# Down projection recast as a seven-product block scheme, with the Hadamard fold of its weights rescheduled through DRAM in the first block

A Trainium2 kernel in Tile, reviewed for correctness before it was run.

## The reference

~~~python
import numpy as np
import jax
import jax.numpy as jnp
def _softmax(x, axis=-1):
    return jax.nn.softmax(x, axis=axis)
def _gelu(x):
    return jax.nn.gelu(x, approximate=True)
def _silu(x):
    return jax.nn.silu(x)
def _sigmoid(x):
    return jax.nn.sigmoid(x)
def _layernorm(x, axis=-1, eps=1e-05):
    m = jnp.mean(x, axis=axis, keepdims=True)
    v = jnp.var(x, axis=axis, keepdims=True)
    return (x - m) / jnp.sqrt(v + eps)
def _scatter_add(tgt, idx, src, axis=0):
    return tgt.at[idx].add(src)
def _segment_sum(src, seg, n):
    return jax.ops.segment_sum(src, seg, n)
kernel_name = 'mk_prb_d1_jaxref_r4_c24616'
def setup_inputs(seed: int=0):
    np.random.seed(seed)
    _w = jnp.asarray
    def _L0_attn_setup():
        import jax, jax.numpy as jnp
        import numpy as np
        from functools import partial
        B, T, C = (4, 512, 512)
        H = C
        LAYER_IDX, TOTAL_LAYERS = (12, 24)
        def wkv_v4(k, v, w, u):
            w_eff = -jnp.exp(w)
            kT = jnp.swapaxes(k, 0, 1)
            vT = jnp.swapaxes(v, 0, 1)
            Bn, Hn = (k.shape[0], k.shape[2])
            aa = jnp.zeros((Bn, Hn), k.dtype)
            bb = jnp.zeros((Bn, Hn), k.dtype)
            pp = jnp.full((Bn, Hn), -1e+38, k.dtype)
            def step(carry, kv_t):
                aa, bb, pp = carry
                kt, vt = kv_t
                ww = u + kt
                p = jnp.maximum(pp, ww)
                e1 = jnp.exp(pp - p)
                e2 = jnp.exp(ww - p)
                y = (e1 * aa + e2 * vt) / (e1 * bb + e2)
                ww2 = w_eff + pp
                p2 = jnp.maximum(ww2, kt)
                e1b = jnp.exp(ww2 - p2)
                e2b = jnp.exp(kt - p2)
                return ((e1b * aa + e2b * vt, e1b * bb + e2b, p2), y)
            _, yT = jax.lax.scan(step, (aa, bb, pp), (kT, vT))
            return jnp.swapaxes(yT, 0, 1)
        key = jax.random.key(seed)
        ks = jax.random.split(key, 8)
        x = jax.random.normal(ks[0], (B, T, C), dtype=jnp.float32)
        li, tl = (float(LAYER_IDX), float(TOTAL_LAYERS))
        ar_c = jnp.arange(C, dtype=jnp.float32)
        mu_k = (ar_c / C) ** (1.0 - li / tl)
        mu_r = mu_k / 2.0
        mu_v = mu_k + 0.3 * li / (tl - 1.0)
        ar_h = jnp.arange(H, dtype=jnp.float32)
        wkv_w = -5.0 + 8.0 * (ar_h / (H - 1)) ** (0.7 + 1.3 * li / (tl - 1.0))
        wkv_u = 0.5 * ((jnp.arange(1, H + 1) % 3).astype(jnp.float32) - 1.0) + jnp.log(0.3)
        s = 1.0 / np.sqrt(C)
        Wr = jax.random.normal(ks[1], (H, C), jnp.float32) * s
        Wk = jax.random.normal(ks[2], (H, C), jnp.float32) * s
        Wv = jax.random.normal(ks[3], (H, C), jnp.float32) * s
        Wo = jax.random.normal(ks[4], (C, H), jnp.float32) * s
        return {'x': x, 'mu_r': mu_r, 'mu_k': mu_k, 'mu_v': mu_v, 'wkv_w': wkv_w, 'wkv_u': wkv_u, 'Wr': Wr, 'Wk': Wk, 'Wv': Wv, 'Wo': Wo}
    _L0_attn_in = _L0_attn_setup()
    def _L0_ffn_setup():
        import jax, jax.numpy as jnp
        import numpy as np
        B, S, D, H = (4, 512, 512, 2048)
        def fwht(x):
            orig_shape = x.shape
            n = orig_shape[-1]
            x = x.reshape(-1, n)
            h = 1
            while h < n:
                xb = x.reshape(-1, n // (2 * h), 2, h)
                a = xb[:, :, 0, :]
                b = xb[:, :, 1, :]
                x = jnp.stack([a + b, a - b], axis=2).reshape(-1, n)
                h *= 2
            scale = jnp.asarray(1.0 / np.sqrt(n), dtype=x.dtype)
            return (x * scale).reshape(orig_shape)
        key = jax.random.key(seed)
        kx, k1, k2, k3 = jax.random.split(key, 4)
        x = jax.random.normal(kx, (B, S, D), dtype=jnp.float32)
        W1 = jax.random.normal(k1, (H, D), dtype=jnp.float32) * (1.0 / np.sqrt(D))
        W2 = jax.random.normal(k2, (D, H), dtype=jnp.float32) * (1.0 / np.sqrt(H))
        W3 = jax.random.normal(k3, (H, D), dtype=jnp.float32) * (1.0 / np.sqrt(D))
        return {'x': x, 'W1': W1, 'W2': W2, 'W3': W3}
    _L0_ffn_in = _L0_ffn_setup()
    _d = {'L0_attn_x': _L0_attn_in['x'], 'L0_attn_mu_r': _L0_attn_in['mu_r'], 'L0_attn_mu_k': _L0_attn_in['mu_k'], 'L0_attn_mu_v': _L0_attn_in['mu_v'], 'L0_attn_wkv_w': _L0_attn_in['wkv_w'], 'L0_attn_wkv_u': _L0_attn_in['wkv_u'], 'L0_attn_Wr': _L0_attn_in['Wr'], 'L0_attn_Wk': _L0_attn_in['Wk'], 'L0_attn_Wv': _L0_attn_in['Wv'], 'L0_attn_Wo': _L0_attn_in['Wo'], 'L0_ffn_W1': _L0_ffn_in['W1'], 'L0_ffn_W2': _L0_ffn_in['W2'], 'L0_ffn_W3': _L0_ffn_in['W3']}
    _x0 = _d['L0_attn_x']
    _d['L0_attn_x'] = jax.random.normal(jax.random.fold_in(jax.random.key(seed), 1), (4, 2048, 512), dtype=_x0.dtype)
    del _x0
    return _d
def reference(L0_attn_x, L0_attn_mu_r, L0_attn_mu_k, L0_attn_mu_v, L0_attn_wkv_w, L0_attn_wkv_u, L0_attn_Wr, L0_attn_Wk, L0_attn_Wv, L0_attn_Wo, L0_ffn_W1, L0_ffn_W2, L0_ffn_W3):
    def _L0_attn_ref(x, mu_r, mu_k, mu_v, wkv_w, wkv_u, Wr, Wk, Wv, Wo):
        import jax, jax.numpy as jnp
        import numpy as np
        from functools import partial
        B, T, C = (4, 512, 512)
        H = C
        LAYER_IDX, TOTAL_LAYERS = (12, 24)
        def wkv_v4(k, v, w, u):
            w_eff = -jnp.exp(w)
            kT = jnp.swapaxes(k, 0, 1)
            vT = jnp.swapaxes(v, 0, 1)
            Bn, Hn = (k.shape[0], k.shape[2])
            aa = jnp.zeros((Bn, Hn), k.dtype)
            bb = jnp.zeros((Bn, Hn), k.dtype)
            pp = jnp.full((Bn, Hn), -1e+38, k.dtype)
            def step(carry, kv_t):
                aa, bb, pp = carry
                kt, vt = kv_t
                ww = u + kt
                p = jnp.maximum(pp, ww)
                e1 = jnp.exp(pp - p)
                e2 = jnp.exp(ww - p)
                y = (e1 * aa + e2 * vt) / (e1 * bb + e2)
                ww2 = w_eff + pp
                p2 = jnp.maximum(ww2, kt)
                e1b = jnp.exp(ww2 - p2)
                e2b = jnp.exp(kt - p2)
                return ((e1b * aa + e2b * vt, e1b * bb + e2b, p2), y)
            _, yT = jax.lax.scan(step, (aa, bb, pp), (kT, vT))
            return jnp.swapaxes(yT, 0, 1)
        shifted = jnp.pad(x, ((0, 0), (1, 0), (0, 0)))[:, :-1]
        xr = mu_r * x + (1.0 - mu_r) * shifted
        xk = mu_k * x + (1.0 - mu_k) * shifted
        xv = mu_v * x + (1.0 - mu_v) * shifted
        r = jnp.einsum('btc,hc->bth', xr, Wr)
        k = jnp.einsum('btc,hc->bth', xk, Wk)
        v = jnp.einsum('btc,hc->bth', xv, Wv)
        wkv = wkv_v4(k, v, wkv_w, wkv_u)
        return jnp.einsum('bth,ch->btc', jax.nn.sigmoid(r) * wkv, Wo)
    def _L0_ffn_ref(x, W1, W2, W3):
        import jax, jax.numpy as jnp
        import numpy as np
        B, S, D, H = (4, 512, 512, 2048)
        def fwht(x):
            orig_shape = x.shape
            n = orig_shape[-1]
            x = x.reshape(-1, n)
            h = 1
            while h < n:
                xb = x.reshape(-1, n // (2 * h), 2, h)
                a = xb[:, :, 0, :]
                b = xb[:, :, 1, :]
                x = jnp.stack([a + b, a - b], axis=2).reshape(-1, n)
                h *= 2
            scale = jnp.asarray(1.0 / np.sqrt(n), dtype=x.dtype)
            return (x * scale).reshape(orig_shape)
        up_gate = jnp.einsum('bsd,hd->bsh', x, W1)
        up_lin = jnp.einsum('bsd,hd->bsh', x, W3)
        hidden = jax.nn.silu(up_gate) * up_lin
        hidden = fwht(hidden)
        out = jnp.einsum('bsh,dh->bsd', hidden, W2)
        return out
    x = L0_attn_x
    xn = _layernorm(x, axis=-1)
    x = x + _L0_attn_ref(xn, L0_attn_mu_r, L0_attn_mu_k, L0_attn_mu_v, L0_attn_wkv_w, L0_attn_wkv_u, L0_attn_Wr, L0_attn_Wk, L0_attn_Wv, L0_attn_Wo) + _L0_ffn_ref(xn, L0_ffn_W1, L0_ffn_W2, L0_ffn_W3)
    return x
_drawn_inputs = setup_inputs
def setup_inputs(seed=0):
    import zlib
    import numpy as np
    out = dict(_drawn_inputs(seed))
    spreads = {}
    factors = {'L0_attn_mu_r': 3.509, 'L0_attn_wkv_u': 64.0}
    for name, (base, spread) in spreads.items():
        noise = np.random.default_rng([zlib.crc32(name.encode()), seed]).standard_normal(out[name].shape)
        drawn = base * np.exp(spread * noise) if base else spread * noise
        out[name] = jnp.asarray(drawn.astype(out[name].dtype))
    for name, factor in factors.items():
        out[name] = (out[name] * factor).astype(out[name].dtype)
    return out
~~~

## The kernel before

This version passed the check below.

~~~python
from contextlib import ExitStack
import concourse.bass as bass
import concourse.tile as tile
from concourse import mybir
from concourse.bass import ds, ts
from concourse._compat import with_exitstack
F32 = mybir.dt.float32
AF = mybir.ActivationFunctionType
ALU = mybir.AluOpType
PSUM = bass.MemoryType.PSUM
DRAM = bass.MemoryType.DRAM
P = 128
H = 512
TB = 2 * H
TP = TB // P
OFF = 4
EPS = 1e-5
PP0 = -1e38
class InOrder:
    def __init__(self, tc, engine):
        self.tc, self.engine = tc, engine
    def __getattr__(self, op):
        issue = getattr(self.engine, op)
        def ordered(*args, **kwargs):
            return self.tc.keep_in_program_order(issue(*args, **kwargs))
        return ordered
@with_exitstack
def tile_rwkv_attn_hadamard_ffn(
    ctx: ExitStack,
    tc: tile.TileContext,
    x: bass.AP,
    xT: bass.AP,
    vecs: bass.AP,
    wrT: bass.AP,
    wkT: bass.AP,
    wvT: bass.AP,
    woT: bass.AP,
    w1T: bass.AP,
    w2T: bass.AP,
    w3T: bass.AP,
    had: bass.AP,
    outT: bass.AP,
    n_batch: int,
):
    nc = tc.nc
    NT, C = x.shape
    F = w1T.shape[1]
    NB = C // P
    KH = NB // 2
    NF = F // P
    ND = NF + NB
    n_blocks = NT // TB
    per_batch = n_blocks // n_batch
    pe, dve, act, pool, sp = (InOrder(tc, e) for e in (nc.tensor, nc.vector, nc.scalar, nc.gpsimd, nc.sync))
    const = ctx.enter_context(tc.tile_pool(name="const", bufs=1))
    ring_a = ctx.enter_context(tc.tile_pool(name="ring_a", bufs=3))
    ring_b = ctx.enter_context(tc.tile_pool(name="ring_b", bufs=2))
    small = ctx.enter_context(tc.tile_pool(name="small", bufs=2))
    ps = ctx.enter_context(tc.tile_pool(name="ps", bufs=1, space=PSUM))
    dram = ctx.enter_context(tc.tile_pool(name="dram", bufs=1, space=DRAM))
    up_w = dram.tile([NF, P, 7, KH, P], F32, name="up_w")
    down_w = dram.tile([NB, P, NF, P], F32, name="down_w")
    stat_d = dram.tile([n_blocks, 2, TB], F32, name="stat_d")
    hid = const.tile([P, NF, TB], F32, name="hid")
    xnT = const.tile([P, NB, OFF + TB], F32, name="xnT")
    tf = const.tile([P, 4, KH, H], F32, name="tf")
    r_sb, k_sb, v_sb = (const.tile([P, NB, TB], F32, name=n) for n in ("r_sb", "k_sb", "v_sb"))
    sa, sb = (const.tile([P, OFF + TB], F32, name=n) for n in ("sa", "sb"))
    e1b, e1 = (const.tile([P, TB], F32, name=n) for n in ("e1b", "e1"))
    banks = [ps.tile([P, H], F32, name=f"bank{b}") for b in range(8)]
    turn = [0]
    def bank():
        turn[0] += 1
        return banks[(turn[0] - 1) % 8]
    x_tok = k_sb.rearrange("p b t -> p (b t)").rearrange("p (t c) -> p t c", c=C)
    spread = v_sb[:, 0:2, :]
    stage = [v_sb[:, 2 + s // 2, ts(s % 2, H)] for s in range(4)]
    mix_of = {1: tf.rearrange("p f k t -> p (f k t)").rearrange("p (b t) -> p b t", t=TB)}
    mix_of[2], mix_of[0] = hid[:, NF // 2 : NF // 2 + NB, :], hid[:, NF // 2 + NB : NF, :]
    vec = const.tile([P, 5, NB], F32, name="vec")
    omm = const.tile([P, 3, NB], F32, name="omm")
    weff = const.tile([P, NB], F32, name="weff")
    had_sb = const.tile([P, P], F32, name="had_sb")
    neg_half = const.tile([P, TP], F32, name="neg_half")
    carry = const.tile([P, NB, 3], F32, name="carry")
    def load_tokens(i):
        sp.dma_start(out=x_tok, in_=x[ds(i * TB, TB), :].rearrange("(p t) c -> p t c", p=P))
    def load_channels(i):
        sp.dma_start(out=xnT[:, :, OFF : OFF + TB], in_=xT[:, ds(i * TB, TB)].rearrange("(b p) t -> p b t", p=P))
    def statistics(i):
        st = small.tile([P, TP, nc.vector.BN_STATS_DIM], F32, tag="st", name=f"st_{i}")
        mv = small.tile([P, TP, nc.vector.BN_AGGR_DIM], F32, tag="mv", name=f"mv_{i}")
        rs = small.tile([P, 2, TP], F32, tag="rs", name=f"rs_{i}")
        for t in range(TP):
            dve.bn_stats(out=st[:, t, :], in_=x_tok[:, t, :])
        for t in range(TP):
            dve.bn_aggr(out=mv[:, t, :], in_=st[:, t, :])
        dve.tensor_scalar(rs[:, 0, :], mv[:, :, 1], EPS, None, ALU.add)
        pool.tensor_tensor(rs[:, 0, :], rs[:, 0, :], neg_half, ALU.pow)
        dve.scalar_tensor_tensor(rs[:, 1, :], mv[:, :, 0], -1.0, rs[:, 0, :], ALU.mult, ALU.mult)
        sp.dma_start(out=stat_d[i].rearrange("s (p t) -> p s t", p=P), in_=rs)
        sp.dma_start(out=spread, in_=stat_d[i].unsqueeze(0).to_broadcast([P, 2, TB]))
    def token_before(i):
        if i % per_batch == 0:
            dve.memset(xnT[:, :, OFF - 1 : OFF], 0.0)
        else:
            dve.tensor_copy(xnT[:, :, OFF - 1 : OFF], xnT[:, :, OFF + TB - 1 : OFF + TB])
    def normalize():
        for b in range(NB):
            eng = dve if b < KH else pool
            for s, op in ((0, ALU.mult), (1, ALU.add)):
                xb = xnT[:, b, OFF : OFF + TB]
                eng.tensor_tensor(xb, xb, spread[:, s, :], op)
    def mixed(kind):
        m = mix_of[kind]
        for b in range(NB):
            act.activation(m[:, b, :], xnT[:, b, OFF - 1 : OFF - 1 + TB], AF.Copy, scale=omm[:, kind, b : b + 1])
            dve.scalar_tensor_tensor(
                m[:, b, :], xnT[:, b, OFF : OFF + TB], vec[:, kind, b : b + 1], m[:, b, :], ALU.mult, ALU.add
            )
    def load_square(i, kind):
        t = ring_b.tile([P, NB, C], F32, tag="b", name=f"w_{i}_{kind}")
        sp.dma_start(out=t, in_=(wrT, wkT, wvT)[kind].rearrange("(b p) h -> p b h", p=P))
        return t
    def projected(kind, w, h, half):
        pt = bank()
        for b in range(NB):
            pe.matmul(
                pt, lhsT=w[:, b, ts(h, P)], rhs=mix_of[kind][:, b, ts(half, H)], start=(b == 0), stop=(b == NB - 1)
            )
        dst = (r_sb, k_sb, v_sb)[kind][:, h, ts(half, H)]
        if kind == 0:
            act.activation(dst, pt, AF.Tanh, scale=0.5)
        else:
            act.copy(dst, pt)
    def wkv(h):
        w_h, u_h = weff[:, h : h + 1], vec[:, 4, h : h + 1]
        r, k, v = r_sb[:, h, :], k_sb[:, h, :], v_sb[:, h, :]
        a0, a1, b0, b1 = sa[:, OFF - 1 : OFF - 1 + TB], sa[:, OFF : OFF + TB], sb[:, OFF - 1 : OFF - 1 + TB], sb[:, OFF : OFF + TB]
        first_a, first_b, last_a, last_b = a0[:, 0:1], b0[:, 0:1], a1[:, TB - 1 : TB], b1[:, TB - 1 : TB]
        tt, stt, scan, copy = dve.tensor_tensor, dve.scalar_tensor_tensor, dve.tensor_tensor_scan, dve.tensor_copy
        cy = [carry[:, h, n : n + 1] for n in range(3)]
        def exp(t):
            act.activation(t, t, AF.Exp)
        copy(first_a, cy[0])
        scan(a1, w_h.to_broadcast([P, TB]), k, first_a, ALU.add, ALU.max)
        tt(b1, k, a1, ALU.subtract)
        yield
        stt(e1b, a0, w_h, a1, ALU.add, ALU.subtract)
        stt(e1, k, u_h, a0, ALU.add, ALU.max)
        stt(k, k, u_h, e1, ALU.add, ALU.subtract)
        tt(e1, a0, e1, ALU.subtract)
        copy(cy[0], last_a)
        yield
        exp(b1)
        exp(e1b)
        yield
        copy(first_a, cy[1])
        tt(a1, b1, v, ALU.mult)
        scan(a1, e1b, a1, first_a, ALU.mult, ALU.add)
        copy(cy[1], last_a)
        yield
        exp(k)
        exp(e1)
        yield
        copy(first_b, cy[2])
        scan(b1, e1b, b1, first_b, ALU.mult, ALU.add)
        copy(cy[2], last_b)
        tt(v, k, v, ALU.mult)
        yield
        num, den = e1, e1b
        tt(den, e1, b0, ALU.mult)
        tt(den, den, k, ALU.add)
        dve.reciprocal(den[:, 0:H], den[:, 0:H])
        yield
        dve.reciprocal(den[:, H:TB], den[:, H:TB])
        yield
        tt(num, e1, a0, ALU.mult)
        tt(num, num, v, ALU.add)
        stt(r, r, 1.0, num, ALU.add, ALU.mult)
        stt(r, r, 0.5, den, ALU.mult, ALU.mult)
        yield
    def half_of(kh, half):
        return xnT[:, kh * KH : (kh + 1) * KH, OFF + half * H : OFF + (half + 1) * H]
    b11, b12, b21, b22 = half_of(0, 0), half_of(0, 1), half_of(1, 0), half_of(1, 1)
    t1, t2, t3, t4 = (tf[:, n] for n in range(4))
    def token_forms():
        sub = ALU.subtract
        pool.tensor_tensor(t1, b12, b11, sub)
        pool.tensor_tensor(t2, b22, t1, sub)
        pool.tensor_tensor(t3, b22, b12, sub)
        pool.tensor_tensor(t4, b21, t2, sub)
    def load_forms(i, j):
        t = ring_a.tile([P, 7, KH, P], F32, tag="a", name=f"up_{i}_{j}")
        if i:
            sp.dma_start(out=t, in_=up_w[j])
            return t
        for n, w, kh in ((0, w1T, 0), (1, w1T, 1), (6, w3T, 0), (3, w3T, 1)):
            src = w[kh * KH * P : (kh + 1) * KH * P, ts(j, P)]
            sp.dma_start(out=t[:, n], in_=src.rearrange("(b p) h -> p b h", p=P))
        sub = ALU.subtract
        pool.tensor_tensor(t[:, 4], t[:, 6], t[:, 3], ALU.add)
        pool.tensor_tensor(t[:, 5], t[:, 4], t[:, 0], sub)
        pool.tensor_tensor(t[:, 2], t[:, 1], t[:, 5], sub)
        pool.tensor_tensor(t[:, 6], t[:, 0], t[:, 6], sub)
        return t
    def up(i, j, w, tail, step):
        if i == 0:
            sp.dma_start(out=up_w[j], in_=w)
        def product(pt, form, right, start):
            for b in range(KH):
                pe.matmul(
                    pt, lhsT=w[:, form, b, :], rhs=right[:, b, :], start=start and b == 0, stop=b == KH - 1,
                    skip_group_check=True,
                )
        h0, h1 = hid[:, j, 0:H], hid[:, j, H:TB]
        s5 = small.tile([P, H], F32, tag="s5", name=f"s5_{i}_{j}")
        pa, pf, pb, pc, pd = (bank() for _ in range(5))
        product(pa, 0, b11, True)
        act.copy(pb, pa)
        product(pf, 4, t1, True)
        act.copy(s5, pf)
        product(pb, 5, t2, False)
        act.copy(pc, pb)
        for f in tail:
            f()
        product(pa, 1, b21, False)
        act.activation(h0, pa, AF.Tanh, scale=0.5)
        product(pb, 6, t3, False)
        act.copy(pd, pb)
        dve.scalar_tensor_tensor(h0, h0, 1.0, pa, ALU.add, ALU.mult)
        step()
        dve.tensor_tensor(pb, pb, s5, ALU.add)
        product(pc, 2, b22, False)
        dve.tensor_tensor(pc, pc, s5, ALU.add)
        product(pd, 3, t4, False)
        step()
        return (
            lambda: act.activation(h1, pc, AF.Tanh, scale=0.5),
            lambda: dve.tensor_tensor(h0, h0, pd, ALU.mult),
            lambda: dve.scalar_tensor_tensor(h1, h1, 1.0, pc, ALU.add, ALU.mult),
            lambda: dve.tensor_tensor(h1, h1, pb, ALU.mult),
        )
    def fold_hadamard():
        Q = C // 2
        area = hid[:, 0:5, :].rearrange("p a t -> p (a t)")[:, 0 : (NF + 2) * Q].rearrange("p (s q) -> p s q", q=Q)
        for q in range(2):
            sp.dma_start(out=area[:, 0:NF, :], in_=w2T[:, ts(q, Q)].rearrange("(j p) c -> p j c", p=P))
            cur, spare = list(range(NF)), [NF, NF + 1]
            s = 1
            while s < NF:
                for a in range(NF):
                    if a & s:
                        continue
                    b = a | s
                    d = spare.pop(0)
                    xa, xb = area[:, cur[a], :], area[:, cur[b], :]
                    dve.tensor_tensor(area[:, d, :], xa, xb, ALU.subtract)
                    dve.tensor_tensor(xa, xa, xb, ALU.add)
                    spare.append(cur[b])
                    cur[b] = d
                s *= 2
                yield
            for n in range(NF // 2 + 1):
                pair = area[:, 2 * n : 2 * n + 2, :].rearrange("p s q -> p (s q)")
                pt = bank()
                pe.matmul(pt, lhsT=had_sb, rhs=pair, start=True, stop=True)
                act.mul(pair, pt, 0.5 / float(F) ** 0.5)
            for j in range(NF):
                src = area[:, cur[j], :].rearrange("p (m c) -> p m c", c=P)
                sp.dma_start(out=down_w[2 * q : 2 * q + 2, :, j, :].rearrange("m p c -> p m c"), in_=src)
            yield
    def load_down(i, m):
        t = ring_b.tile([P, ND, P], F32, tag="b", name=f"dw_{i}_{m}")
        sp.dma_start(out=t[:, 0:NF, :], in_=down_w[m])
        sp.dma_start(out=t[:, NF:ND, :], in_=woT[:, ts(m, P)].rearrange("(b p) c -> p b c", p=P))
        return t
    def down(i, m, half, w):
        slot = 2 * (m % 2) + half
        res = stage[slot]
        sp.dma_start(out=res, in_=xT[ts(m, P), ds(i * TB + half * H, H)])
        pt = bank()
        for n in range(ND):
            right = hid[:, n, ts(half, H)] if n < NF else r_sb[:, n - NF, ts(half, H)]
            pe.matmul(pt, lhsT=w[:, n, :], rhs=right, start=(n == 0), stop=(n == ND - 1))
        dve.tensor_tensor(res, pt, res, ALU.add)
        sp.dma_start(out=outT[ts(m, P), ds(i * TB + half * H, H)], in_=res)
    load_tokens(0)
    load_channels(0)
    sp.dma_start(out=vec, in_=vecs.rearrange("p (v c) -> p v c", v=5))
    sp.dma_start(out=had_sb, in_=had)
    w_next = load_square(0, 1)
    pool.memset(neg_half, -0.5)
    statistics(0)
    dve.tensor_scalar(omm, vec[:, 0:3, :], -1.0, 1.0, ALU.mult, ALU.add)
    act.activation(weff, vec[:, 3, :], AF.Exp)
    dve.tensor_scalar(weff, weff, -1.0, None, ALU.mult)
    token_before(0)
    normalize()
    mixed(1)
    fold = fold_hadamard()
    for i in range(n_blocks):
        last = i + 1 == n_blocks
        if i % per_batch == 0:
            dve.memset(carry[:, :, 0:1], PP0)
            dve.memset(carry[:, :, 1:3], 0.0)
        pieces = (None for h in range(NB) for _ in wkv(h))
        def step():
            next(pieces, None)
        for kind, after in ((1, 2), (2, 0), (0, None)):
            w = w_next
            if after is not None:
                w_next = load_square(i, after)
                mixed(after)
            if kind == 2:
                token_forms()
            for n in range(2 * NB):
                projected(kind, w, n // 2, n % 2)
                if i == 0 and kind != 1 and n % 2:
                    next(fold, None)
                if i and kind == 2 and n in (2, 5):
                    step()
                if i and kind == 0 and n in (1, 4, 7):
                    step()
        for _ in fold:
            pass
        forms = [load_forms(i, 0), load_forms(i, 1)]
        tail = ()
        for j in range(NF):
            if j + 2 < NF:
                forms.append(load_forms(i, j + 2))
            if j == NF - 2:
                w_next = load_down(i, 0)
            tail = up(i, j, forms[j], tail, step)
        for f in tail:
            f()
        for _ in pieces:
            pass
        if not last:
            load_tokens(i + 1)
        for m in range(NB):
            w = w_next
            w_next = load_down(i, m + 1) if m + 1 < NB else None if last else load_square(i + 1, 1)
            for half in range(2):
                down(i, m, half, w)
                if last:
                    continue
                if (m, half) == (0, 0):
                    token_before(i + 1)
                    load_channels(i + 1)
                    statistics(i + 1)
                if (m, half) == (1, 1):
                    normalize()
                if (m, half) == (2, 1):
                    mixed(1)
def kernel(**inputs):
    import numpy as np
    import concourse.bacc as bacc
    from concourse.bass_utils import run_bass_kernel_spmd
    a = {n.split("_", 1)[1]: np.asarray(v) for n, v in inputs.items()}
    x = a["attn_x"]
    B, T, C = x.shape
    vecs = np.stack([a["attn_" + n] for n in ("mu_r", "mu_k", "mu_v", "wkv_w", "wkv_u")])
    vecs = vecs.reshape(5, C // P, P).transpose(2, 0, 1).reshape(P, 5 * (C // P))
    had = np.ones((1, 1), np.float32)
    while had.shape[0] < P:
        had = np.block([[had, had], [had, -had]])
    arrays = {
        "x": x.reshape(B * T, C),
        "xT": x.reshape(B * T, C).T,
        "vecs": vecs,
        "wrT": a["attn_Wr"].T,
        "wkT": a["attn_Wk"].T,
        "wvT": a["attn_Wv"].T,
        "woT": a["attn_Wo"].T,
        "w1T": a["ffn_W1"].T,
        "w2T": a["ffn_W2"].T,
        "w3T": a["ffn_W3"].T,
        "had": had,
    }
    arrays = {n: np.ascontiguousarray(v) for n, v in arrays.items()}
    nc = bacc.Bacc("TRN2", target_bir_lowering=False, num_devices=1)
    args = {
        n: nc.dram_tensor(n, v.shape, mybir.dt.from_np(v.dtype), kind="ExternalInput").ap() for n, v in arrays.items()
    }
    out = nc.dram_tensor("out", (C, B * T), F32, kind="ExternalOutput").ap()
    with tile.TileContext(nc) as tc:
        tile_rwkv_attn_hadamard_ffn(tc, **args, outT=out, n_batch=B)
    r = run_bass_kernel_spmd(nc, [arrays], core_ids=[0])
    return r.results[0]["out"].T.reshape(B, T, C)
~~~

## The change

The down projection, FFN and attention output together, is rewritten from a plain 20-step accumulation into the seven-product Winograd form that the up projection already uses, saving an eighth of its matmuls. The folded W2 goes to `fold_w`. `down_forms` then builds the seven weight combinations for each of ten row pairs into `down_w`, and `load_down` streams one form at a time. The Hadamard fold of the first block is spread over the projections and the first `up` steps, and the preparation of the next block's tokens runs between the seven products.

~~~diff
--- before.py
+++ after.py
@@ -47,9 +47,9 @@
     F = w1T.shape[1]
     NB = C // P
     KH = NB // 2
     NF = F // P
-    ND = NF + NB
+    NR = (NF + NB) // 2
     n_blocks = NT // TB
     per_batch = n_blocks // n_batch
     pe, dve, act, pool, sp = (InOrder(tc, e) for e in (nc.tensor, nc.vector, nc.scalar, nc.gpsimd, nc.sync))
     const = ctx.enter_context(tc.tile_pool(name="const", bufs=1))
@@ -58,9 +58,10 @@
     small = ctx.enter_context(tc.tile_pool(name="small", bufs=2))
     ps = ctx.enter_context(tc.tile_pool(name="ps", bufs=1, space=PSUM))
     dram = ctx.enter_context(tc.tile_pool(name="dram", bufs=1, space=DRAM))
     up_w = dram.tile([NF, P, 7, KH, P], F32, name="up_w")
-    down_w = dram.tile([NB, P, NF, P], F32, name="down_w")
+    fold_w = dram.tile([NF, P, C], F32, name="fold_w")
+    down_w = dram.tile([P, NR, 7, KH, P], F32, name="down_w")
     stat_d = dram.tile([n_blocks, 2, TB], F32, name="stat_d")
     hid = const.tile([P, NF, TB], F32, name="hid")
     xnT = const.tile([P, NB, OFF + TB], F32, name="xnT")
     tf = const.tile([P, 4, KH, H], F32, name="tf")
@@ -74,8 +75,10 @@
         return banks[(turn[0] - 1) % 8]
     x_tok = k_sb.rearrange("p b t -> p (b t)").rearrange("p (t c) -> p t c", c=C)
     spread = v_sb[:, 0:2, :]
     stage = [v_sb[:, 2 + s // 2, ts(s % 2, H)] for s in range(4)]
+    u2_of = [e1b[:, ts(g, H)] for g in range(KH)]
+    x22_of = [e1[:, ts(g, H)] for g in range(KH)]
     mix_of = {1: tf.rearrange("p f k t -> p (f k t)").rearrange("p (b t) -> p b t", t=TB)}
     mix_of[2], mix_of[0] = hid[:, NF // 2 : NF // 2 + NB, :], hid[:, NF // 2 + NB : NF, :]
     vec = const.tile([P, 5, NB], F32, name="vec")
     omm = const.tile([P, 3, NB], F32, name="omm")
@@ -189,21 +192,23 @@
         pool.tensor_tensor(t1, b12, b11, sub)
         pool.tensor_tensor(t2, b22, t1, sub)
         pool.tensor_tensor(t3, b22, b12, sub)
         pool.tensor_tensor(t4, b21, t2, sub)
+    def seven_forms(t):
+        sub = ALU.subtract
+        pool.tensor_tensor(t[:, 4], t[:, 6], t[:, 3], ALU.add)
+        pool.tensor_tensor(t[:, 5], t[:, 4], t[:, 0], sub)
+        pool.tensor_tensor(t[:, 2], t[:, 1], t[:, 5], sub)
+        pool.tensor_tensor(t[:, 6], t[:, 0], t[:, 6], sub)
     def load_forms(i, j):
         t = ring_a.tile([P, 7, KH, P], F32, tag="a", name=f"up_{i}_{j}")
         if i:
             sp.dma_start(out=t, in_=up_w[j])
             return t
         for n, w, kh in ((0, w1T, 0), (1, w1T, 1), (6, w3T, 0), (3, w3T, 1)):
             src = w[kh * KH * P : (kh + 1) * KH * P, ts(j, P)]
             sp.dma_start(out=t[:, n], in_=src.rearrange("(b p) h -> p b h", p=P))
-        sub = ALU.subtract
-        pool.tensor_tensor(t[:, 4], t[:, 6], t[:, 3], ALU.add)
-        pool.tensor_tensor(t[:, 5], t[:, 4], t[:, 0], sub)
-        pool.tensor_tensor(t[:, 2], t[:, 1], t[:, 5], sub)
-        pool.tensor_tensor(t[:, 6], t[:, 0], t[:, 6], sub)
+        seven_forms(t)
         return t
     def up(i, j, w, tail, step):
         if i == 0:
             sp.dma_start(out=up_w[j], in_=w)
@@ -240,52 +245,121 @@
             lambda: dve.tensor_tensor(h0, h0, pd, ALU.mult),
             lambda: dve.scalar_tensor_tensor(h1, h1, 1.0, pc, ALU.add, ALU.mult),
             lambda: dve.tensor_tensor(h1, h1, pb, ALU.mult),
         )
-    def fold_hadamard():
-        Q = C // 2
-        area = hid[:, 0:5, :].rearrange("p a t -> p (a t)")[:, 0 : (NF + 2) * Q].rearrange("p (s q) -> p s q", q=Q)
-        for q in range(2):
-            sp.dma_start(out=area[:, 0:NF, :], in_=w2T[:, ts(q, Q)].rearrange("(j p) c -> p j c", p=P))
-            cur, spare = list(range(NF)), [NF, NF + 1]
-            s = 1
-            while s < NF:
-                for a in range(NF):
-                    if a & s:
-                        continue
-                    b = a | s
-                    d = spare.pop(0)
-                    xa, xb = area[:, cur[a], :], area[:, cur[b], :]
-                    dve.tensor_tensor(area[:, d, :], xa, xb, ALU.subtract)
-                    dve.tensor_tensor(xa, xa, xb, ALU.add)
-                    spare.append(cur[b])
-                    cur[b] = d
-                s *= 2
-                yield
-            for n in range(NF // 2 + 1):
-                pair = area[:, 2 * n : 2 * n + 2, :].rearrange("p s q -> p (s q)")
-                pt = bank()
-                pe.matmul(pt, lhsT=had_sb, rhs=pair, start=True, stop=True)
-                act.mul(pair, pt, 0.5 / float(F) ** 0.5)
-            for j in range(NF):
-                src = area[:, cur[j], :].rearrange("p (m c) -> p m c", c=P)
-                sp.dma_start(out=down_w[2 * q : 2 * q + 2, :, j, :].rearrange("m p c -> p m c"), in_=src)
-            yield
-    def load_down(i, m):
-        t = ring_b.tile([P, ND, P], F32, tag="b", name=f"dw_{i}_{m}")
-        sp.dma_start(out=t[:, 0:NF, :], in_=down_w[m])
-        sp.dma_start(out=t[:, NF:ND, :], in_=woT[:, ts(m, P)].rearrange("(b p) c -> p b c", p=P))
+    Q = C // 2
+    fold_area = hid[:, 3:8, :].rearrange("p a t -> p (a t)")[:, 0 : (NF + 2) * Q].rearrange("p (s q) -> p s q", q=Q)
+    def fold_load(q):
+        sp.dma_start(out=fold_area[:, 0:NF, :], in_=w2T[:, ts(q, Q)].rearrange("(j p) c -> p j c", p=P))
+    def fold_butterflies():
+        cur, spare = list(range(NF)), [NF, NF + 1]
+        s = 1
+        while s < NF:
+            for a in range(NF):
+                if a & s:
+                    continue
+                b = a | s
+                d = spare.pop(0)
+                xa, xb = fold_area[:, cur[a], :], fold_area[:, cur[b], :]
+                dve.tensor_tensor(fold_area[:, d, :], xa, xb, ALU.subtract)
+                dve.tensor_tensor(xa, xa, xb, ALU.add)
+                spare.append(cur[b])
+                cur[b] = d
+            s *= 2
+        return cur
+    def fold_products(q, cur):
+        for n in range(NF // 2 + 1):
+            pair = fold_area[:, 2 * n : 2 * n + 2, :].rearrange("p s q -> p (s q)")
+            pt = bank()
+            pe.matmul(pt, lhsT=had_sb, rhs=pair, start=True, stop=True)
+            act.mul(pair, pt, 0.5 / float(F) ** 0.5)
+        for j in range(NF):
+            sp.dma_start(out=fold_w[j, :, ts(q, Q)], in_=fold_area[:, cur[j], :])
+    def down_forms(n):
+        t = ring_b.tile([P, 8, KH, P], F32, tag="b", name=f"df_{n}")
+        for kh in range(2):
+            if n < NF // 2:
+                src = fold_w[kh * (NF // 2) + n]
+            else:
+                src = woT[ts(kh * KH + n - NF // 2, P), :]
+            src = src.rearrange("p (m g c) -> p m g c", m=2, c=P)
+            for mh, form in ((0, (0, 1)[kh]), (1, (6, 3)[kh])):
+                sp.dma_start(out=t[:, form], in_=src[:, mh])
+        seven_forms(t)
+        sp.dma_start(out=down_w[:, n], in_=t[:, 0:7])
+    def load_down(i, form):
+        t = ring_b.tile([P, NR, KH, P], F32, tag="b", name=f"dw_{i}_{form}")
+        sp.dma_start(out=t, in_=down_w[:, :, form])
         return t
-    def down(i, m, half, w):
-        slot = 2 * (m % 2) + half
-        res = stage[slot]
-        sp.dma_start(out=res, in_=xT[ts(m, P), ds(i * TB + half * H, H)])
-        pt = bank()
-        for n in range(ND):
-            right = hid[:, n, ts(half, H)] if n < NF else r_sb[:, n - NF, ts(half, H)]
-            pe.matmul(pt, lhsT=w[:, n, :], rhs=right, start=(n == 0), stop=(n == ND - 1))
-        dve.tensor_tensor(res, pt, res, ALU.add)
-        sp.dma_start(out=outT[ts(m, P), ds(i * TB + half * H, H)], in_=res)
+    def rows(kh, half):
+        n = NF // 2
+        pieces = [hid[:, kh * n + 2 * a : kh * n + 2 * a + 2, ts(half, H)] for a in range(n // 2)]
+        return pieces + [r_sb[:, kh * KH : (kh + 1) * KH, ts(half, H)]]
+    def down(i, w_first, between, w_after):
+        y11, y12, y21, y22 = rows(0, 0), rows(0, 1), rows(1, 0), rows(1, 1)
+        w = {0: w_first}
+        order = (0, 1, 4, 2, 5, 6, 3)
+        def product(form, pts, right, start, then):
+            k = order.index(form)
+            w[k + 1] = load_down(i, order[k + 1]) if k < 6 else w_after()
+            for g in range(KH):
+                for n in range(NR):
+                    pe.matmul(
+                        pts[g], lhsT=w[k][:, n, g, :], rhs=right[n // 2][:, n % 2, :],
+                        start=start and n == 0, stop=n == NR - 1, skip_group_check=True,
+                    )
+                then(g)
+        def difference(out, x0, x1):
+            for o, p0, p1 in zip(out, x0, x1):
+                dve.tensor_tensor(o, p0, p1, ALU.subtract)
+        def at(mh, g, half):
+            return ts(mh * KH + g, P), ds(i * TB + half * H, H)
+        def residual(slot, mh, g, half):
+            c, t = at(mh, g, half)
+            sp.dma_start(out=slot, in_=xT[c, t])
+        def store(slot, mh, g, half):
+            c, t = at(mh, g, half)
+            sp.dma_start(out=outT[c, t], in_=slot)
+        add = dve.tensor_tensor
+        pa, pb, pc = ([bank() for _ in range(KH)] for _ in range(3))
+        s5 = [small.tile([P, H], F32, tag="s5", name=f"s5_{i}_d{g}") for g in range(KH)]
+        for g in range(KH):
+            residual(stage[g], 0, g, 0)
+        product(0, pa, y11, True, lambda g: act.copy(pb[g], pa[g]))
+        difference(y11, y12, y11)
+        next(between)
+        def c11(g):
+            add(stage[g], pa[g], stage[g], ALU.add)
+            store(stage[g], 0, g, 0)
+            residual(stage[2 + g], 0, g, 1)
+            residual(x22_of[g], 1, g, 1)
+        product(1, pa, y21, False, c11)
+        product(4, pc, y11, True, lambda g: act.copy(s5[g], pc[g]))
+        difference(y12, y22, y12)
+        for g in range(KH):
+            add(x22_of[g], x22_of[g], s5[g], ALU.add)
+        next(between)
+        product(2, pc, y22, False, lambda g: None)
+        difference(y22, y22, y11)
+        def u2(g):
+            act.copy(u2_of[g], pb[g])
+        product(5, pb, y22, False, u2)
+        difference(y21, y21, y22)
+        for g in range(KH):
+            add(u2_of[g], u2_of[g], stage[2 + g], ALU.add)
+            add(stage[2 + g], pc[g], u2_of[g], ALU.add)
+            store(stage[2 + g], 0, g, 1)
+            residual(stage[g], 1, g, 0)
+        next(between)
+        def c22(g):
+            add(x22_of[g], pb[g], x22_of[g], ALU.add)
+            store(x22_of[g], 1, g, 1)
+        product(6, pb, y12, False, c22)
+        def c21(g):
+            add(stage[g], pb[g], stage[g], ALU.add)
+            store(stage[g], 1, g, 0)
+        product(3, pb, y21, False, c21)
+        return w[7]
     load_tokens(0)
     load_channels(0)
     sp.dma_start(out=vec, in_=vecs.rearrange("p (v c) -> p v c", v=5))
     sp.dma_start(out=had_sb, in_=had)
@@ -297,63 +371,71 @@
     dve.tensor_scalar(weff, weff, -1.0, None, ALU.mult)
     token_before(0)
     normalize()
     mixed(1)
-    fold = fold_hadamard()
+    fold_load(0)
     for i in range(n_blocks):
         last = i + 1 == n_blocks
         if i % per_batch == 0:
             dve.memset(carry[:, :, 0:1], PP0)
             dve.memset(carry[:, :, 1:3], 0.0)
         pieces = (None for h in range(NB) for _ in wkv(h))
         def step():
             next(pieces, None)
+        if i == 0:
+            mixed(2)
+            mixed(0)
+            folded = fold_butterflies()
         for kind, after in ((1, 2), (2, 0), (0, None)):
             w = w_next
             if after is not None:
                 w_next = load_square(i, after)
-                mixed(after)
+                if i:
+                    mixed(after)
             if kind == 2:
                 token_forms()
             for n in range(2 * NB):
                 projected(kind, w, n // 2, n % 2)
-                if i == 0 and kind != 1 and n % 2:
-                    next(fold, None)
                 if i and kind == 2 and n in (2, 5):
                     step()
                 if i and kind == 0 and n in (1, 4, 7):
                     step()
-        for _ in fold:
-            pass
+                if i == 0 and kind == 0 and n == 3:
+                    fold_products(0, folded)
         forms = [load_forms(i, 0), load_forms(i, 1)]
         tail = ()
         for j in range(NF):
             if j + 2 < NF:
                 forms.append(load_forms(i, j + 2))
+            if i == 0 and j == 0:
+                fold_load(1)
+                folded = fold_butterflies()
+            if i == 0 and j == 2:
+                fold_products(1, folded)
+            if i == 0 and 3 <= j < 3 + NR:
+                down_forms(j - 3)
             if j == NF - 2:
                 w_next = load_down(i, 0)
             tail = up(i, j, forms[j], tail, step)
         for f in tail:
             f()
         for _ in pieces:
             pass
+        def next_tokens():
+            if not last:
+                token_before(i + 1)
+                load_channels(i + 1)
+                statistics(i + 1)
+            yield
+            if not last:
+                normalize()
+            yield
+            if not last:
+                mixed(1)
+            yield
         if not last:
             load_tokens(i + 1)
-        for m in range(NB):
-            w = w_next
-            w_next = load_down(i, m + 1) if m + 1 < NB else None if last else load_square(i + 1, 1)
-            for half in range(2):
-                down(i, m, half, w)
-                if last:
-                    continue
-                if (m, half) == (0, 0):
-                    token_before(i + 1)
-                    load_channels(i + 1)
-                    statistics(i + 1)
-                if (m, half) == (1, 1):
-                    normalize()
-                if (m, half) == (2, 1):
-                    mixed(1)
+        w_next = down(i, w_next, next_tokens(), lambda: None if last else load_square(i + 1, 1))
 def kernel(**inputs):
     import numpy as np
     import concourse.bacc as bacc
     from concourse.bass_utils import run_bass_kernel_spmd
~~~

## The check

The check is the build for the chip, then a run in the instruction-level simulator with its race detector on. The run must end, and the outputs must be finite and agree with the reference within bounds. The ways it can end:

A. it passes
B. a data race: two accesses to the same memory (SBUF, PSUM or DRAM) that nothing orders, a PSUM bank conflict among them
C. a semaphore race: a wait that different increments can meet, or an increment or clear that is not ordered with a wait and can change what the wait sees
D. deadlock or hang: instructions wait on each other for ever, whether the build finds the cycle, the simulator stops, or the run times out
E. NaN or inf turns up in an output or on the way
F. wrong values: finite, but they differ from the reference by more than the check allows
G. a read of memory that was never written or still holds another tile's data, or an access out of bounds
H. the build refuses the kernel: no space, an operand or instruction that the hardware rules do not allow, or a check of the builder such as low-precision accumulation
I. the chip stops the program with an error

## The review, before the run

**Algebra of `down`.** `seven_forms` gives S1=A21+A22 (form 4), S2=S1−A11 (5), S4=A12−S2 (2) and S3=A11−A21 (6).
- The in-place differences give y11=T1, y12=T3, y22=B22−T1=T2 and y21=B21−T2, each after the last product that needs the old value.
- The outputs are C11=P1+P2, C12=U2+P5+P3, C22=U3+P5 and C21=U3+A22(B21−T2). Residual and store coordinates match. Safe.

**Layouts.** `rows` pairs chunk n with hid[8kh+n] for n<8, and with r_sb[2kh+n−8] after that. `down_forms` takes the same rows of `fold_w` and `woT`, with columns split (m g c)=(2,2,128). Safe.

**Written bits.** `pb` in `down` is seeded by `act.copy(pb[g], pa[g])` and accumulated with start=False. The Trainium skill's PSUM page says engine writes leave the bits alone. Every bank has already taken full [128,512] matmuls, so the bits are set. `pc` starts with start=True. Safe.

**Slots.** `ring_b` has two slots and `down` holds w[k] and w[k+1]; the slot needed belongs to w[k−1], whose matmuls are earlier in the code. The two `s5` tiles fit two slots. The largest `ring_b` tile is still 10,240 bytes. `t[:, 7]` in `down_forms` is never written and never read. No deadlock or space problem.

**Reused SBUF.** e1, e1b and v_sb rows 2 and 3 are free once `for _ in pieces: pass` has drained wkv. `fold_area` is hid rows 3 to 7, disjoint from both mixes (8 to 15). `up(3)` is the first writer of row 3, after the stores traced at j == 2. All 18 fold slots are written before the Hadamard matmuls read them. `between` yields three times and is advanced three times. Safe.

**PSUM banks around the fold.** This place deserves the least trust. `up` returns a `tail` of four operations that still have to read its `pb`, `pc` and `pd`. They run only inside the next `up` (for the last `up` of a block, right after the loop). This works when five turns of `bank()` follow five, because the next `up` reaches only banks the tail does not need.

The new line `fold_products(1, folded)` at j == 2 sits between `up(1)` and the `up(2)` call that runs its tail. It takes nine turns of an eight-bank ring. Counting turns in block 0:
- 24 projections plus 9 for the first fold make 33 turns (0 to 32).
- `up(0)` takes turns 33–37, banks 1–5.
- `up(1)` takes turns 38–42: pa=6, pf=7, pb=0, pc=1, pd=2.
- `fold_products(1)` takes turns 43–51: banks 3,4,5,6,7,0,1,2,3. Fold pairs n=5, 6 and 7 overwrite banks 0, 1 and 2 with start=True.
- `up(2)` takes banks 4,5,6,7,0 and runs the tail before `act.copy(pd, pb)` touches bank 0.

The tail of `up(1)` therefore computes `h1` entirely from Hadamard products and multiplies `h0` by one. Tile sees one persistent tile per bank and orders accesses as the code writes them, so overwrite-then-read is properly synchronised. That means no race, no foreign tile and no unwritten bytes. The first `fold_products` call is harmless, because `projected` drains its bank at once. The old fold also ran only before the first `up`.

**Size of the error.** All of hid[:, 1, :] is wrong for tokens 0–1023 of batch 0. The unscaled fold products have a standard deviation near 1 (2048 terms of variance 1/2048), so everything stays finite. One hidden chunk in sixteen is replaced by unrelated data of similar size. The error is about 0.2 on outputs of order 1 to 2, across all 512 channels of an eighth of the tokens. That is far beyond fp32 rounding.

Chances: A 3%, B 2%, C 0.5%, D 2%, E 1%, F 88%, G 1.5%, H 1.5%, I 0.5%.

Forecast: F.

## The result

The version gave wrong values.

~~~text
output 0 (4, 2048, 512): relative error 9.176e-02 (under 2e-2 is asked for); farthest at (0, 189, 170): 1.422225832939148 for -6.894580364227295
~~~

## The repair

A later version passed the same check. Against the failing version:

~~~diff
--- before.py
+++ after.py
@@ -410,6 +410,9 @@
                 fold_load(1)
                 folded = fold_butterflies()
             if i == 0 and j == 2:
+                for f in tail:
+                    f()
+                tail = ()
                 fold_products(1, folded)
             if i == 0 and 3 <= j < 3 + NR:
                 down_forms(j - 3)
~~~

## Why

**The fault.** `up` does not finish its own chunk. It returns four operations that still read `pc`, `pd` and `pb`, and the next `up` runs them in `for f in tail:`. Between two calls, three banks of the ring therefore hold live data that `bank()` knows nothing about.

The change puts `fold_products(1, folded)` at `if i == 0 and j == 2:`, ahead of the `up` call that receives that tail. It takes nine turns (`range(NF // 2 + 1)` with NF = 16) of an eight-bank ring, so it reuses every bank wherever it starts.

**The count in block 0.** The projections take 24 turns and `fold_products(0, folded)` takes 9, so `up` at j = 0 starts at turn 33.

| Code | Turns | Banks |
|---|---|---|
| `up`, j = 0 | 33–37 | 1, 2, 3, 4, 5 |
| `up`, j = 1 | 38–42 | pa 6, pf 7, pb 0, pc 1, pd 2 |
| `fold_products(1, folded)` | 43–51 | 3, 4, 5, 6, 7, 0, 1, 2, 3 |

Products n = 5, 6 and 7 of the fold, each with `start=True`, replace banks 0, 1 and 2. The tail of j = 1 then runs inside `up` at j = 2:
- h0 is multiplied by fold product 7 in place of `pd`.
- h1 is built wholly from fold products 6 and 5.

So `hid[:, 1, :]` is wrong for the first 1024 tokens. Each bank is one persistent tile and accesses are ordered as the code issues them. The reads are thus ordered after the overwrite, the bytes are written and finite, and only the comparison can object.

**The message.** Token 189 of batch 0 lies in block 0, in the half held by h0. The difference there is about 8.3, far above the typical error of about 0.2 that unit-variance gates give.

A likely explanation lies in the inputs. `L0_attn_x` is drawn with `jax.random.fold_in(jax.random.key(seed), 1)` and W1 with the second key of a split of the same seed. If the two keys coincide, and draws of different shapes share their leading values, row t of batch 0 is W1 row t up to scale. The gate of hidden unit t at token t is then near sqrt(512) = 22.6.

Hidden unit 189 is in chunk 1 (128–255), the corrupted chunk, so the wrong factor would be magnified exactly there. With that included, an error-to-reference norm ratio comes out near 0.09. This step was not run, and neither the key behaviour nor the definition of "relative error" is shown.

**The repair.** The added `for f in tail:` / `f()` puts the four reads ahead of the fold's matmuls in code order, so those matmuls must wait for them. `tail = ()` keeps `up` at j = 2 from applying the same operations to `hid[:, 1, :]` a second time. All added lines belong to the cure, which moves the reads ahead of the overwrite and changes no bound. They run once, in block 0.

The repaired version passed the same check with nothing else altered. The seven-product `down`, `down_forms`, the `fold_w` and `down_w` layouts and the reuse of `e1`, `e1b` and `stage` therefore did not cause the failure.

**Why the old version passed.** It ran the fold among the projections and finished it with `for _ in fold:` before the first `up`. `projected` copies its bank out before returning, so no live bank was outstanding. The first call, `fold_products(0, folded)`, still sits in that place.

**Not settled.** No dump of `hid` is shown, so the corrupted chunk rests on the count, on the reported token and on the repair.

## On a chip

Yes: a chip would give the same kind of wrong numbers with no error, because the program itself orders the overwrite before the read. This rests on the code and on the Trainium skill's page "PSUM — Partial Sum Buffer", by which a first matmul of a group overwrites the data it addresses; no chip run is shown.

## The review in hindsight

The review was right in both cause and letter. The deciding step was to treat the returned `tail` as three banks still in use and then count turns of `bank()` through the new call: "It takes nine turns of an eight-bank ring." It also explained why neither the race detector nor the unwritten-memory check would object, which kept B and G low.

One real flaw is the size: "The error is about 0.2 on outputs of order 1 to 2". That took every gate as having unit variance. The reported point is off by about 8.3. The input code deserved a look here, since `x` and `W1` are drawn from keys derived from one seed, and a coincidence of the two would make some gates very large. The forecast did not depend on it, as 0.2 on an eighth of the tokens is already well over the bound if the relative error is a ratio of norms.

## What to carry to other kernels

When work that takes buffers from a rotating ring is moved to a new place in the code, list which ring entries are still to be read there, including reads deferred in returned closures. If the moved work takes at least as many turns as the ring has entries, it reuses all of them, whatever the starting turn. With persistent tiles a framework that orders accesses as written will order the overwrite faithfully before the late read, so a race or unwritten-memory check has nothing to report; counting turns in the code or comparing with a reference can show it.
